# Reordering of the per-graph node pipeline: message and affinity sums, deferred NMP stores, a split plain aggregate, and first weight loads moved into the node phase

A Trainium2 kernel in Tile, reviewed for correctness before it was run.

## The reference

~~~python
import numpy as np
import jax
import jax.numpy as jnp
def _softmax(x, axis=-1):
    return jax.nn.softmax(x, axis=axis)
def _gelu(x):
    return jax.nn.gelu(x, approximate=True)
def _silu(x):
    return jax.nn.silu(x)
def _sigmoid(x):
    return jax.nn.sigmoid(x)
def _layernorm(x, axis=-1, eps=1e-5):
    m = jnp.mean(x, axis=axis, keepdims=True)
    v = jnp.var(x, axis=axis, keepdims=True)
    return (x - m) / jnp.sqrt(v + eps)
def _scatter_add(tgt, idx, src, axis=0):
    return tgt.at[idx].add(src)
def _segment_sum(src, seg, n):
    return jax.ops.segment_sum(src, seg, n)
kernel_name = 'mk_adj_preln_d1_adj_256_d506c4'
def setup_inputs(seed: int = 0):
    np.random.seed(seed)
    _w = jnp.asarray
    def _rec_inputs():
        import jax
        import jax.numpy as jnp
        _gk = jax.random.key(seed)
        x = 7.22e-05 + 1 * jax.random.normal(jax.random.fold_in(_gk, 1), (32, 512, 256), jnp.float32)
        _a = jax.random.bernoulli(jax.random.fold_in(_gk, 2), 0.015625, (32, 512, 512))
        _a = jnp.logical_or(_a, jnp.swapaxes(_a, -1, -2))
        _a = jnp.logical_or(_a, jnp.eye(512, dtype=bool))
        _af = _a.astype(jnp.float32)
        adj = _af
        return x, adj
    x, adj = _rec_inputs()
    def _L0_gnn_setup():
        import jax, jax.numpy as jnp
        import numpy as np
        from jax import lax
        DIM = 256
        EPS = 1e-05
        def _bn(h, g, b, m, v):
            scale = g / jnp.sqrt(v + EPS)
            return h * scale[None, :, None] + (b - m * scale)[None, :, None]
        def _conv1d(h, w, pad):
            return lax.conv_general_dilated(h, w, window_strides=(1,), padding=[(pad, pad)], dimension_numbers=('NCH', 'OIH', 'NCH'))
        key = jax.random.key(seed)
        ks = jax.random.split(key, 16)
        bs, n, d = (16, 2048, DIM)
        s = 0.05
        return {'x': jax.random.normal(ks[0], (bs, n, d), jnp.float32), 'mask': jnp.ones((bs, n, n), jnp.float32), 'w_se': jax.random.normal(ks[1], (3, d), jnp.float32) * s, 'b_se': jnp.zeros((3,), jnp.float32), 'conv1_w': jax.random.normal(ks[2], (d, d, 1), jnp.float32) * s, 'bn1_g': jnp.ones((d,), jnp.float32), 'bn1_b': jnp.zeros((d,), jnp.float32), 'bn1_m': jnp.zeros((d,), jnp.float32), 'bn1_v': jnp.ones((d,), jnp.float32), 'conv2_w': jax.random.normal(ks[3], (d, d, 17), jnp.float32) * s, 'bn2_g': jnp.ones((d,), jnp.float32), 'bn2_b': jnp.zeros((d,), jnp.float32), 'bn2_m': jnp.zeros((d,), jnp.float32), 'bn2_v': jnp.ones((d,), jnp.float32), 'w_msg': jax.random.normal(ks[4], (d, d), jnp.float32) * s, 'b_msg': jnp.zeros((d,), jnp.float32), 'w_ih': jax.random.normal(ks[5], (3 * d, 2 * d), jnp.float32) * s, 'b_ih': jnp.zeros((3 * d,), jnp.float32), 'w_hh': jax.random.normal(ks[6], (3 * d, d), jnp.float32) * s, 'b_hh': jnp.zeros((3 * d,), jnp.float32)}
    _L0_gnn_all = _L0_gnn_setup()
    _L0_gnn_in = {k: v for k, v in _L0_gnn_all.items() if k in ('w_se', 'b_se', 'conv1_w', 'bn1_g', 'bn1_b', 'bn1_m', 'bn1_v', 'conv2_w', 'bn2_g', 'bn2_b', 'bn2_m', 'bn2_v', 'w_msg', 'b_msg', 'w_ih', 'b_ih', 'w_hh', 'b_hh', )}
    del _L0_gnn_all
    return {
        "x": x,
        "adj": adj,
        "L0_gnn_w_se": _L0_gnn_in["w_se"],
        "L0_gnn_b_se": _L0_gnn_in["b_se"],
        "L0_gnn_conv1_w": _L0_gnn_in["conv1_w"],
        "L0_gnn_bn1_g": _L0_gnn_in["bn1_g"],
        "L0_gnn_bn1_b": _L0_gnn_in["bn1_b"],
        "L0_gnn_bn1_m": _L0_gnn_in["bn1_m"],
        "L0_gnn_bn1_v": _L0_gnn_in["bn1_v"],
        "L0_gnn_conv2_w": _L0_gnn_in["conv2_w"],
        "L0_gnn_bn2_g": _L0_gnn_in["bn2_g"],
        "L0_gnn_bn2_b": _L0_gnn_in["bn2_b"],
        "L0_gnn_bn2_m": _L0_gnn_in["bn2_m"],
        "L0_gnn_bn2_v": _L0_gnn_in["bn2_v"],
        "L0_gnn_w_msg": _L0_gnn_in["w_msg"],
        "L0_gnn_b_msg": _L0_gnn_in["b_msg"],
        "L0_gnn_w_ih": _L0_gnn_in["w_ih"],
        "L0_gnn_b_ih": _L0_gnn_in["b_ih"],
        "L0_gnn_w_hh": _L0_gnn_in["w_hh"],
        "L0_gnn_b_hh": _L0_gnn_in["b_hh"],
    }
def reference(x, adj, L0_gnn_w_se, L0_gnn_b_se, L0_gnn_conv1_w, L0_gnn_bn1_g, L0_gnn_bn1_b, L0_gnn_bn1_m, L0_gnn_bn1_v, L0_gnn_conv2_w, L0_gnn_bn2_g, L0_gnn_bn2_b, L0_gnn_bn2_m, L0_gnn_bn2_v, L0_gnn_w_msg, L0_gnn_b_msg, L0_gnn_w_ih, L0_gnn_b_ih, L0_gnn_w_hh, L0_gnn_b_hh):
    import jax
    import jax.numpy as jnp
    def _L0_gnn_ref(x, mask, w_se, b_se, conv1_w, bn1_g, bn1_b, bn1_m, bn1_v, conv2_w, bn2_g, bn2_b, bn2_m, bn2_v, w_msg, b_msg, w_ih, b_ih, w_hh, b_hh):
        import jax, jax.numpy as jnp
        import numpy as np
        from jax import lax
        DIM = 256
        EPS = 1e-05
        def _bn(h, g, b, m, v):
            scale = g / jnp.sqrt(v + EPS)
            return h * scale[None, :, None] + (b - m * scale)[None, :, None]
        def _conv1d(h, w, pad):
            return lax.conv_general_dilated(h, w, window_strides=(1,), padding=[(pad, pad)], dimension_numbers=('NCH', 'OIH', 'NCH'))
        d = x.shape[-1]
        xc = jnp.transpose(x, (0, 2, 1))
        h = _bn(_conv1d(xc, conv1_w, 0), bn1_g, bn1_b, bn1_m, bn1_v)
        h = jax.nn.relu(h)
        h = _bn(_conv1d(h, conv2_w, 8), bn2_g, bn2_b, bn2_m, bn2_v)
        x_conv = jnp.transpose(jax.nn.relu(h + xc), (0, 2, 1))
        s = x @ w_se.T + b_se
        sq = jnp.sum(s * s, axis=-1)
        dist = sq[:, :, None] + sq[:, None, :] - 2.0 * jnp.einsum('bnd,bmd->bnm', s, s)
        A = jnp.exp(-dist) * mask
        msg = jax.nn.relu(x @ w_msg.T + b_msg)
        x_nmp = jnp.einsum('bnm,bmd->bnd', A, msg)
        x_in = jnp.concatenate([x_conv, x_nmp], axis=-1)
        gi = x_in @ w_ih.T + b_ih
        gh = x @ w_hh.T + b_hh
        gi_r, gi_z, gi_n = (gi[..., :d], gi[..., d:2 * d], gi[..., 2 * d:])
        gh_r, gh_z, gh_n = (gh[..., :d], gh[..., d:2 * d], gh[..., 2 * d:])
        r = jax.nn.sigmoid(gi_r + gh_r)
        z = jax.nn.sigmoid(gi_z + gh_z)
        nn_ = jnp.tanh(gi_n + r * gh_n)
        return (1.0 - z) * nn_ + z * x
    h = jnp.maximum(_layernorm(x, axis=-1), 0.0)
    x = x + _L0_gnn_ref(h, adj, L0_gnn_w_se, L0_gnn_b_se, L0_gnn_conv1_w, L0_gnn_bn1_g, L0_gnn_bn1_b, L0_gnn_bn1_m, L0_gnn_bn1_v, L0_gnn_conv2_w, L0_gnn_bn2_g, L0_gnn_bn2_b, L0_gnn_bn2_m, L0_gnn_bn2_v, L0_gnn_w_msg, L0_gnn_b_msg, L0_gnn_w_ih, L0_gnn_b_ih, L0_gnn_w_hh, L0_gnn_b_hh)
    return x
~~~

## The kernel before

This version passed the check below.

Parts that the change does not touch are left out, as marked.

~~~python
from contextlib import ExitStack, contextmanager
from functools import partial
import numpy as np
import concourse.bass as bass
import concourse.tile as tile
from concourse import mybir
from concourse.masks import make_identity
from concourse._compat import with_exitstack
FP = mybir.dt.float32
AF = mybir.ActivationFunctionType
ALU = mybir.AluOpType
P = 128
LN_EPS = 1e-5
BN_EPS = 1e-5
VEC = ["b_ih", "b_hh", "bn1_g", "bn1_b", "bn1_m", "bn1_v", "bn2_g", "bn2_b", "bn2_m", "bn2_v"]
V = 64
L = 80
UNITS = L // 2
ROWS = 2 * UNITS
def dft_constants(taps, tokens):
    u = np.arange(L)[:, None]
    f = np.arange(1, UNITS)[None, :]
# ... lines 23 to 39 left out
    pieces, spans = [], []
    for r in range(0, len(rows), P):
        first, last = r // ROWS, (r + P - 1) // ROWS
        spans.append((max(0, first * V - taps // 2), min(tokens, last * V - taps // 2 + L)))
        pieces.append(rows[r : r + P, slice(*spans[-1])])
    groups = np.zeros((P, ROWS))
    for q in range(4):
# ... lines 47 to 64 left out
):
    nc = tc.nc
    B, N, D = x.shape
    KT = w2T.shape[1]
    PAD = KT // 2
    NS = w_seT.shape[1]
    DC = D // P
    NC = N // P
    G = 3 * D
    W = N // V
    GB = P // W
    NG = B // GB
    K3 = 3
    consts = ctx.enter_context(tc.tile_pool(name="consts", bufs=1))
    dram = ctx.enter_context(tc.tile_pool(name="dram", bufs=1, space=bass.MemoryType.DRAM))
    psum = ctx.enter_context(tc.tile_pool(name="psum", bufs=8, space=bass.MemoryType.PSUM))
    pools = {}
    outer = ExitStack()
    work = pools["work"] = outer.enter_context(tc.tile_pool(name="work", bufs=2, reuse_waits="tile"))
    early = outer.enter_context(tc.tile_pool(name="early", bufs=1, reuse_waits="tile"))
    wts = outer.enter_context(tc.tile_pool(name="wts", bufs=3, reuse_waits="tile"))
    def bank(name):
        return psum.tile([P, N], FP, tag="bank", name=name)
    X, ADJ, XN, HT, HQ, H1, MSG, A, NMP, ST, SL, SR = ({} for _ in range(12))
    XP, HP, NP, CP, YT, RZ, NT, OUT, AT, TS, MS = ({} for _ in range(11))
    def load_rows(dst, src, queue):
        for g in range(4):
            queue.dma_start(dst[32 * g : 32 * (g + 1)], src[64 * g : 64 * (g + 1)].rearrange("(e i) o -> i e o", e=DC))
    def load_x(b, queue=nc.sync):
        X[b] = pools["ahead" if b == GB else "first"].tile([P, NC, D], FP, tag="x", name=f"x_{b}", bufs=1 if b == GB else 3)
        queue.dma_start(X[b], x[b].rearrange("(c p) d -> p c d", p=P))
    ident = consts.tile([P, P], FP, name="ident")
    make_identity(nc, ident)
    minus_half = consts.tile([P, 8], FP, name="minus_half")
# ... lines 99 to 101 left out
    vec = consts.tile([P, ncol], FP, name="vec")
    nc.scalar.dma_start(vec, vecs)
    w1 = early.tile([P, DC, D], FP, name="w1")
    fwd = early.tile([P, 2 * L], FP, name="fwd")
    taps = early.tile([P, ROWS], FP, name="taps")
    back = consts.tile([P, back_np.shape[1]], FP, name="back")
    GC = G // P
    at, cols, n = {}, {}, 0
    for name in VEC:
        w = GC if name in ("b_ih", "b_hh") else DC
        cols[name] = slice(n, n + w)
        at[name] = vec[:, cols[name]]
        n += w
    brz = consts.tile([P, 2 * DC], FP, name="brz")
    vech = consts.tile([P, ncol], FP, name="vech")
    b_in, b_hn = (vech[:, cols[name]][:, 2 * DC :] for name in ("b_ih", "b_hh"))
    vec2 = early.tile([P, DC, ncol], FP, name="vec2")
    scale2, shift2 = (consts.tile([P, DC], FP, name=f"bn2_{k}") for k in ("scale", "shift"))
# ... lines 120 to 140 left out
    scale1, shift1 = (consts.tile([P, DC], FP, name=f"bn1_{k}") for k in ("scale", "shift"))
    row1 = [bank(f"row1_{i}") for i in range(2)]
    shift1_row = early.tile([P, D], FP, name="shift1_row")
# ... lines 144 to 148 left out
    def load_w1():
        t = W2P["w1"] = pools["gen"].tile([P, PI, D], FP, tag="w2p", name="w1_in", bufs=2)
# ... lines 151 to 158 left out
    wmsg = early.tile([P, DC, D + NS], FP, name="wmsg")
    bmsg = early.tile([P, D + NS], FP, name="bmsg")
    load_weights = [
        partial(nc.sync.dma_start, back, nc.inline_tensor(back_np, name="dft_back").ap()),
        partial(load_rows, wmsg[:, :, :D], w_msgT, nc.sync),
        partial(load_rows, wmsg[:, :, D:], w_seT, nc.sync),
        partial(nc.sync.dma_start, bmsg[:, :D], b_msg.to_broadcast([P, D])),
        partial(nc.sync.dma_start, bmsg[:, D:], b_se.rearrange("t o -> o t").to_broadcast([P, NS])),
        load_vectors,
        vectors,
    ]
    fl = early.tile([P, NC, 32], FP, name="fl")
    fr = early.tile([P, NC, 4, 32], FP, name="fr")
# ... lines 172 to 175 left out
    WD = dram.tile([ROWS, D * D + 4 * D], FP, name="wd")
    YD = [dram.tile([P, ROWS, D], FP, name=f"yd_{g}") for g in range(NG)]
    HD = [dram.tile([P, DC, N], FP, name=f"hd_{b}") for b in range(B)]
    ND = [dram.tile([P, DC, N], FP, name=f"nd_{b}") for b in range(B)]
    WS = [dram.tile([P, 7, 3, P], FP, name=f"ws_{k}") for k in range(K3)]
    QI = D // 4
    PI = 8
    SI = 4
    W2P, WST, STATS = {}, {}, {}
    def load_taps(gen, pc, queue=nc.gpsimd):
        t = W2P[pc] = gen.tile([P, PI, D], FP, tag="w2p", name=f"w2p_{pc}", bufs=2)
# ... lines 187 to 190 left out
    def weights_to_freq(gen, pc, i):
        per = N // D
        s = i % SI
        if s == 0:
            for q in range(4):
                WST[q] = gen.tile([ROWS, SI, D], FP, tag="wst", name=f"wst_{pc}_{i}_{q}", bufs=8)
        ps = []
        for q in range(4):
            p = bank(f"pw_{pc}_{i}_{q}")
            nc.tensor.matmul(p[:ROWS, :], taps[32 * q : 32 * q + KT, :],
                             W2P[pc][32 * q : 32 * q + KT, i : i + per, :], start=True, stop=True)
            ps.append(p)
        for q in range(4):
            dst = WST[q][:, s : s + per, :]
            src = ps[q][:ROWS, :].rearrange("r (i d) -> r i d", d=D)
            if (pc or i >= SI) and (q == 3 or (q == 1 and s == 0)):
                nc.vector.tensor_copy(dst, src)
            else:
                nc.scalar.copy(dst, src)
        if s + per == SI:
# ... lines 211 to 217 left out
    def statistics(b):
        stats = work.tile([P, NC, 6], FP, tag="stats", name=f"stats_{b}")
        mv = work.tile([P, NC, 2], FP, tag="mv", name=f"mv_{b}")
# ... lines 221 to 224 left out
        rstd = work.tile([P, NC], FP, tag="rstd", name=f"rstd_{b}")
# ... lines 226 to 228 left out
    def normalise(b, by_scalar=False):
        mv, rstd = STATS.pop(b)
        XN[b] = pools["first"].tile([P, NC, D], FP, tag="xn", name=f"xn_{b}", bufs=2)
        if by_scalar:
            shift = work.tile([P, NC], FP, tag="shift", name=f"shift_{b}")
            nc.vector.scalar_tensor_tensor(shift, mv[:, :, 0], -1.0, rstd, op0=ALU.mult, op1=ALU.mult)
        for c in range(NC):
            dst, src = by_half(XN[b][:, c, :]), halves(X[b][:, c, :])
            if by_scalar:
                nc.scalar.activation(dst, src, AF.Identity, bias=shift[:, c : c + 1], scale=rstd[:, c : c + 1])
            else:
                nc.vector.tensor_scalar(dst, src, mv[:, c, 0:1], rstd[:, c : c + 1], op0=ALU.subtract, op1=ALU.mult)
        del X[b]
    def transpose_h(b):
        HT[b] = work.tile([P, DC, N], FP, tag="hT", name=f"hT_{b}")
        for dc in range(DC):
            p = bank(f"phT_{b}_{dc}")
            for c in range(NC):
                nc.tensor.transpose(p[:, c * P : (c + 1) * P], XN[b][:, c, dc * P : (dc + 1) * P], ident)
            if b == 0 and dc > 0:
                nc.scalar.activation(HT[b][:, dc, :], p, AF.Relu)
            else:
                nc.vector.tensor_scalar(HT[b][:, dc, :], p, 0.0, None, op0=ALU.max)
        nc.sync.dma_start(HD[b], HT[b])
        del XN[b]
    def conv1(b):
        H1[b] = pools["first"].tile([P, NC, D], FP, tag="h1", name=f"h1_{b}", bufs=2)
# ... lines 256 to 266 left out
        if b % GB != GB - 1:
            del HT[b]
    def windows_to_freq(b, xf):
        w0 = (b % GB) * W
        per = 2
        for ic in range(DC):
            for c0 in range(0, NC, per):
# ... lines 274 to 277 left out
                w = w0 + 2 * c0
                nc.scalar.copy(xf[:, ic, :, w : w + 2 * per],
                               p[:, : per * 2 * L].rearrange("p (w f) -> p f w", f=L))
        del H1[b]
    WT, WSUM, BOTH = {}, {}, {}
    def load_unit(g, u, pool=wts):
        t = WT[g, u] = pool.tile([P, 2, DC, D], FP, tag="wt", name=f"wt_{g}_{u}")
        for k in range(2):
            nc.sync.dma_start(t[:, k], WD[2 * u + k, : D * D].rearrange("(p i o) -> p i o", i=DC, o=D))
    def sum_unit(pw, g, u):
        t = WSUM[g, u] = pw.tile([P, DC, D], FP, tag="wsum", name=f"wsum_{g}_{u}", bufs=2)
        nc.gpsimd.tensor_tensor(t, WT[g, u][:, 0], WT[g, u][:, 1], op=ALU.add)
    def factors_of(xf, u):
        return xf[:, :, 2 * u, :], xf[:, :, 2 * u + 1, :]
    def prepare(pw, g, u, xf):
        if (g, u) not in WT:
            load_unit(g, u)
        if u > 0:
            if (g, u) not in WSUM:
                sum_unit(pw, g, u)
            re, im = factors_of(xf, u)
            both = BOTH[g, u] = pw.tile([P, DC, P], FP, tag="both", name=f"both_{g}_{u}", bufs=2)
            nc.gpsimd.tensor_tensor(both, re, im, op=ALU.add)
    def product(pw, g, u, xf, later=None):
        if u > 0 and (g, u) not in BOTH or (g, u) not in WT:
            prepare(pw, g, u, xf)
        wt = WT.pop((g, u))
        re, im = factors_of(xf, u)
        wr, wi = wt[:, 0], wt[:, 1]
        y = pw.tile([P, 2, D], FP, tag="y", name=f"y_{g}_{u}", bufs=3)
        p = bank(f"py_{g}_{u}")
        k1, k2 = p[:, :D], p[:, D:]
        if u == 0:
            terms = [(k1, re, wr), (k2, im, wi)]
        else:
            both, wsum = BOTH.pop((g, u)), WSUM.pop((g, u))
            k3 = bank(f"py2_{g}_{u}")[:, :D]
# ... lines 315 to 319 left out
        if u == 0:
            nc.scalar.copy(y_re, halves(k1))
            nc.scalar.copy(y_im, halves(k2))
        else:
            nc.scalar.copy(y_re, halves(k1))
            nc.scalar.mul(y_im, halves(k1), -2.0)
            nc.vector.tensor_sub(y_re, y_re, halves(k2))
            nc.vector.tensor_add(y_im, y_im, halves(k3))
        store = partial(nc.scalar.dma_start, YD[g][:, 2 * u : 2 * u + 2, :], y)
        if later is None:
            store()
        else:
            later.append(store)
    def load_adj(b):
        ADJ[b] = pools["nodes"].tile([P, N // 32, P], FP, tag="adj", name=f"adj_{b}", bufs=2)
# ... lines 335 to 337 left out
    def load_h(b):
        HT[b] = work.tile([P, DC, N], FP, tag="hT", name=f"hT2_{b}")
# ... lines 340 to 344 left out
    def by_chunks(b):
        HQ[b] = work.tile([P, DC, N], FP, tag="hq", name=f"hq_{b}", bufs=2)
        for ic in range(DC):
            nc.scalar.copy(chunks(HQ[b][:, ic, :]), by_chunk(HT[b][:, ic, :]))
        del HT[b]
    def message(b, halves=range(2)):
        if 0 in halves:
            MSG[b] = pools["nodes"].tile([P, NC, D], FP, tag="msg", name=f"msg_{b}", bufs=3)
            ST[b] = pools["nodes"].tile([P, 2, NC, NS], FP, tag="st", name=f"st_{b}", bufs=2)
        hq = HQ[b]
        h = NC // 2
        for c0 in (h * k for k in halves):
            m = MSG[b][:, c0 : c0 + h, :]
            for j in range(h):
                c = c0 + j
# ... lines 360 to 366 left out
        if 1 in halves:
            del HQ[b]
    def features(b):
        st = ST.pop(b)
        nc.vector.tensor_mul(st[:, 1], st[:, 0], st[:, 0])
# ... lines 372 to 376 left out
    def factors(b):
        p = bank(f"psl_{b}")
        nc.tensor.transpose(p[:, :P], fl.rearrange("p c k -> p (c k)"), ident)
        t = SL[b] = pools["nodes"].tile([P, P], FP, tag="sl", name=f"sl_{b}", bufs=2)
        nc.scalar.copy(t, p[:, :P])
        p = bank(f"psr_{b}")
        for c in range(NC):
            nc.tensor.transpose(p[:, c * P : (c + 1) * P], fr[:, c].rearrange("p g k -> p (g k)"), ident)
        t = SR[b] = pools["nodes"].tile([P, N], FP, tag="sr", name=f"sr_{b}", bufs=2)
        nc.scalar.copy(by_chunk(t), chunks(p))
    def turn(b, mcs):
        for mc in mcs:
            at = AT[b, mc] = pools["nodes"].tile([P, N], FP, tag="at", name=f"at_{b}_{mc}", bufs=2)
            nc.vector.transpose(at.rearrange("p (j k) -> p j k", k=32), ADJ[b][:, :, 32 * mc : 32 * (mc + 1)])
        if NC - 1 in mcs:
            del ADJ[b]
    def exponents(b):
        A[b] = pools["nodes"].tile([P, NC, N], FP, tag="A", name=f"A_{b}", bufs=2)
        sl, sr = SL.pop(b), SR.pop(b)
        pd = [bank(f"pd_{b}_{mc}") for mc in range(NC)]
        for mc in range(NC):
            rows = slice(32 * mc, 32 * mc + 3 * NS)
            nc.tensor.matmul(pd[mc], sl[rows, :], sr[rows, :], start=True, stop=True)
        for mc in range(NC):
            nc.scalar.activation(A[b][:, mc, :], pd[mc], AF.Exp)
    def masked(b, mcs):
        for mc in mcs:
            nc.vector.tensor_mul(A[b][:, mc, :], A[b][:, mc, :], AT.pop((b, mc)))
    H = N // 2
    def quads(t, width):
        return [t[:, 2 * k : 2 * k + 2, width * j : width * (j + 1)] for k in range(2) for j in range(2)]
    def affinity_sums(b):
        b11, b12, b21, b22 = quads(A[b], H)
        t = TS[b] = pools["nodes"].tile([P, 3, 2, H], FP, tag="ts", name=f"ts_{b}", bufs=1)
        sub = ALU.subtract
        nc.gpsimd.tensor_tensor(t[:, 0], b22, b12, op=sub)
        nc.gpsimd.tensor_tensor(b12, b12, b11, op=sub)
        nc.gpsimd.tensor_tensor(t[:, 1], b22, b12, op=sub)
        nc.gpsimd.tensor_tensor(t[:, 2], b21, t[:, 1], op=sub)
    def message_sums(b):
        a11, a21, a12, a22 = quads(MSG[b], P)
        t = MS[b] = pools["nodes"].tile([P, 3, 2, P], FP, tag="ms", name=f"ms_{b}", bufs=1)
        sub = ALU.subtract
        nc.gpsimd.tensor_tensor(t[:, 0], a11, a21, op=sub)
        nc.gpsimd.tensor_tensor(a21, a21, a22, op=ALU.add)
        nc.gpsimd.tensor_tensor(t[:, 1], a21, a11, op=sub)
        nc.gpsimd.tensor_tensor(t[:, 2], a12, t[:, 1], op=sub)
    def aggregate(b):
        NMP[b] = work.tile([P, DC, N], FP, tag="nmp", name=f"nmp_{b}", bufs=1)
        for dc in range(DC):
            p = bank(f"pn_{b}_{dc}")
            for mc in range(NC):
                nc.tensor.matmul(p, MSG[b][:, mc, dc * P : (dc + 1) * P], A[b][:, mc, :],
                                 start=(mc == 0), stop=(mc == NC - 1))
            nc.scalar.copy(NMP[b][:, dc, :], p)
        del MSG[b], A[b]
    def aggregate7(b):
        m11, s1, m12, m22 = quads(MSG.pop(b), P)
        b11, t1, b21, b22 = quads(A.pop(b), H)
        (s3, s2, s4), (t3, t2, t4) = ([t[:, n] for n in range(3)] for t in (MS.pop(b), TS.pop(b)))
        nmp = NMP[b] = work.tile([P, DC, N], FP, tag="nmp", name=f"nmp_{b}", bufs=1)
        c11, c12, c21, c22 = (nmp[:, i, H * j : H * (j + 1)] for i in range(2) for j in range(2))
        p1 = pools["nodes"].tile([P, H], FP, tag="p7", name=f"p7_{b}", bufs=2)
        def add_product(bk, left, right, first):
            for k in range(2):
                nc.tensor.matmul(bk, left[:, k, :], right[:, k, :], start=(first and k == 0), stop=(k == 1),
                                 skip_group_check=True)
        x, y, z = (bank(f"pn{k}_{b}")[:, :H] for k in range(3))
        add_product(x, m11, b11, True)
        nc.scalar.copy(p1, x)
        add_product(y, s2, t2, True)
        nc.scalar.copy(c12, y)
        add_product(z, s1, t1, True)
        nc.scalar.copy(c21, z)
        add_product(x, m12, b21, False)
        nc.scalar.copy(c11, x)
        add_product(y, s3, t3, False)
        nc.scalar.copy(c22, y)
        nc.vector.tensor_add(c12, c12, p1)
        nc.vector.tensor_add(c22, c22, p1)
        nc.vector.tensor_add(c22, c22, c21)
        add_product(z, s4, b22, False)
        nc.vector.tensor_add(c12, c12, z)
        add_product(y, m22, t4, False)
        nc.vector.tensor_add(c21, p1, y)
    def save_nmp(b):
        nc.scalar.dma_start(ND[b], NMP.pop(b))
    Q1, Q6, Q2, Q7, Q5, Q4, Q3 = range(7)
    B11, B12, B21, B22 = range(4)
    def combine_weights():
        steps = []
        for k, src in enumerate((w_hhT, w_ihT[D:], w_ihT[:D])):
            w, t = (pools["sums"].tile([P, n, 3 * P], FP, tag=f"w{n}", name=f"w{n}_{k}", bufs=m) for n, m in ((4, 1), (7, 2)))
            rows = w.rearrange("p (c h) m -> p c (h m)", c=DC)
            load = (partial(nc.sync.dma_start, rows, src.rearrange("(c p) m -> p c m", p=P)) if k == 1 else
                    partial(load_rows, rows, src, nc.sync))
            if k == 0:
                steps.append([])
            steps[-1].append(load)
            if k > 0:
                steps.append([])
            a11, a21, a12, a22 = (
                w[:, 2 * c : 2 * c + 2].rearrange("p h m -> p (h m)").rearrange("p (g i o) -> p g i o", i=2, o=32)[:, :, i]
# ... lines 480 to 486 left out
            ):
                steps.append([partial(nc.gpsimd.tensor_tensor, q[dst], x1, x2, op=op)])
                if kept:
                    steps[-1].append(partial(nc.scalar.copy, q[kept[0]], kept[1]))
            steps[-1].append(partial(nc.sync.dma_start, WS[k], t.rearrange("p q (g o) -> p q g o", o=P)))
        return steps
    def load_combined(sw, q0, q1):
        for k in range(K3):
            nc.gpsimd.dma_start(sw[:, k, q0:q1], WS[k][:, q0:q1])
    def load_pair(p, queue=nc.sync):
        YT[p] = [pools["ops"].tile([P, len(spans), D], FP, tag="yt", name=f"yt_{p}_{j}", bufs=4) for j in range(2)]
        HP[p] = pools["ops"].tile([P, 8, N], FP, tag="hp", name=f"hp_{p}")
        NP[p] = pools["ops"].tile([P, 7, N], FP, tag="np", name=f"np_{p}")
# ... lines 500 to 507 left out
    def load_pair_x(p):
        XP[p] = []
        for b in (2 * p, 2 * p + 1):
            t = pools["work"].tile([P, N // 32, D // 4], FP, tag="x", name=f"xb_{b}", bufs=3)
            for g in range(4):
                nc.sync.dma_start(t[32 * g : 32 * (g + 1)], quarter(x[b], g))
            XP[p].append(t)
    def quarter(src, g):
        return src[:, 64 * g : 64 * (g + 1)].rearrange("(j t) d -> t j d", t=32)
    def operands(t, keep):
        t3 = 7 if keep else B12
        return [t[:, i, :] for i in (B11, 5, B21, t3, 4, 6, B22)]
    def sums(t, keep):
        t3 = 7 if keep else B12
        sub = ALU.subtract
        for dst, a, b in ((4, B12, B11), (5, B22, 4), (6, B21, 5), (t3, B22, B12)):
            nc.gpsimd.tensor_tensor(t[:, dst, :], t[:, a, :], t[:, b, :], op=sub)
    def inverse(p):
        CP[p] = pools["ops"].tile([P, 7, N], FP, tag="cp", name=f"cp_{p}")
        for j in range(2):
            for oc in range(DC):
                bk = bank(f"pc2_{2 * p + j}_{oc}")
                n = 0
                for c, (t0, t1) in enumerate(spans):
                    nc.tensor.matmul(bk[:, t0:t1], YT[p][j][:, c, oc * P : (oc + 1) * P], back[:, n : n + t1 - t0],
                                     start=(c == 0), stop=(c == len(spans) - 1), skip_group_check=True)
                    n += t1 - t0
                xc = CP[p][:, 2 * oc + j, :]
                nc.vector.scalar_tensor_tensor(xc, bk, scale2[:, oc : oc + 1], HP[p][:, 2 * oc + j, :],
                                               op0=ALU.mult, op1=ALU.add)
                nc.scalar.activation(xc, xc, AF.Relu, bias=shift2[:, oc : oc + 1], scale=1.0)
        del YT[p]
    def into(bk, q, o, ks, terms, first, t=slice(0, N)):
        for i, k in enumerate(ks):
            nc.tensor.matmul(bk[:, t], sw[:, k, q, o, :], terms[k][q][:, t], start=(first and i == 0), stop=(i == len(ks) - 1),
                             skip_group_check=True)
    def temp(role, name):
        return pools["late"].tile([P, N], FP, tag=role, name=f"{role}_{name}", bufs=2)
    def gates_rz(p, terms, between, outs=range(2)):
        if 0 in outs:
            RZ[p] = pools["late"].tile([P, 2 * DC, 2, N], FP, tag="rz", name=f"rz_{p}", bufs=1)
# ... lines 549 to 587 left out
    def last_z(p, terms):
        d, o, ks = RZ[p], 1, range(K3)
        def gated(src, other, i, j, t=slice(0, N)):
            z, g = d[:, DC + i, j, t], DC + i
            if other is not None:
                nc.vector.tensor_add(z, other[:, t], src[:, t])
                src = z
# ... lines 595 to 597 left out
        def turned(i, j, t=slice(0, N)):
            dst, (js, half) = d[:, i, j, t], places(i, t)
            nc.vector.tensor_mul(dst, dst, d[:, DC + i, j, t])
            if (p, j) not in OUT:
                OUT[p, j] = pools["late"].tile([P, N // 32, D // 4], FP, tag="o", name=f"o_{p}_{j}", bufs=2)
# ... lines 603 to 643 left out
    def gate_n(p, terms, last):
        rz, o = RZ[p], 2
        NT[p] = nt = pools["late"].tile([P, DC, 2, N], FP, tag="nt", name=f"nt_{p}", bufs=2)
# ... lines 647 to 651 left out
        def scaled(bk, other, other_i, i, j):
            n = nt[:, i, j, :]
            if other is None:
                nc.vector.scalar_tensor_tensor(n, bk, b_hn[:, i : i + 1], rz[:, i, j, :], op0=add, op1=mul)
            else:
                nc.vector.scalar_tensor_tensor(n, bk, b_hn[:, i : i + 1], other, op0=add, op1=add)
                nc.vector.tensor_mul(n, n, rz[:, i, j, :])
# ... lines 659 to 690 left out
        for i, j in ((0, 0), (1, 1), (1, 0), (0, 1)):
            (nc.gpsimd if last else nc.vector).tensor_tensor(rz[:, i, j, :], HP[p][:, 2 * i + j, :], nt[:, i, j, :],
                                                             op=ALU.subtract)
            if last and j == 0:
                early_out(p, i, j)
            elif not last:
                blend(p, i, j, nc.gpsimd if p == B // 2 - 2 and i != j else nc.vector)
    def early_out(p, i, j):
        if (i, j) == (0, 0):
            OUT[p] = pools["work"].tile([P, N // 32, D // 4], FP, tag="x", name=f"on_{p}", bufs=3)
# ... lines 701 to 703 left out
        if i != j:
            (nc.gpsimd if j else nc.vector).tensor_tensor(XP[p][j], XP[p][j], o, op=ALU.add)
    def blend(p, i, j, engine):
        n, d = NT[p][:, i, j, :], RZ[p][:, i, j, :]
        engine.tensor_tensor(d, d, RZ[p][:, DC + i, j, :], op=ALU.mult)
        engine.tensor_tensor(n, n, d, op=ALU.add)
    def to_tokens(p, j, dc, src=None):
        if (p, j) not in OUT:
            OUT[p, j] = pools["late"].tile([P, N // 32, D // 4], FP, tag="o", name=f"o_{p}_{j}", bufs=2)
        nc.vector.transpose(OUT[p, j][:, :, 32 * dc : 32 * (dc + 1)], (NT[p][:, dc, j, :] if src is None else src).rearrange("p (j k) -> p j k", k=32))
    def finish(p, j):
        for dc in range(DC):
            to_tokens(p, j, dc)
        nc.vector.tensor_add(XP[p][j], XP[p][j], OUT.pop((p, j)))
        store(p, j, [nc.sync])
    def store(p, j, queues, t=slice(0, N)):
        js = slice(t.start // 32, t.stop // 32)
        for g in range(4):
            queues[g % len(queues)].dma_start(quarter(out[2 * p + j], g)[:, js], XP[p][j][32 * g : 32 * (g + 1), js])
    def spread(todo, i, n):
        return todo[len(todo) * i // n : len(todo) * (i + 1) // n]
    def first_part(g, freq, between, left=()):
        b0, b1 = g * GB, (g + 1) * GB
        for b in range(b0, b0 + 3):
            if b not in X and (g == 0 or b == b0):
                load_x(b)
        if g == 0:
            t = XN[b0] = pools["first"].tile([P, NC, D], FP, tag="xn", name="rows", bufs=2)
# ... lines 732 to 737 left out
            bn1_row(1, shift1, ones, diags)
        if b0 not in STATS:
            statistics(b0)
        normalise(b0)
# ... lines 742 to 745 left out
        def fill():
            for step in left.pop(0) if left else ():
                step()
        if g > 0:
# ... lines 750 to 759 left out
        for b in range(b0, b1):
            if b + 3 < b1:
                load_x(b + 3, nc.sync if b < 3 else nc.gpsimd)
            if b == b0:
                conv1(b)
                one, two = between(0) if g == 0 else ([], [])
                for step in one:
                    step()
                fill()
                if g == 0:
                    transpose_h(b + 1)
                    statistics(b + 2)
                    normalise(b + 2)
                else:
                    normalise(b + 2)
                    transpose_h(b + 1)
                fill()
                xf, last_two = freq(g), two
                continue
            if g == 0:
                slots = last_two if b == b0 + 1 else between(b - b0)
                def slot():
                    for step in slots.pop(0) if slots else ():
                        step()
                if b == b0 + 1:
# ... lines 785 to 802 left out
                if b == b1 - 1:
                    by_chunks(b)
                    load_h(b0 + 1)
                windows_to_freq(b - 1, xf)
                slot()
                continue
# ... lines 809 to 814 left out
            one, two = between(b - b0)
            conv1(b)
            if b == b1 - 1:
                load_h(b0)
            for step in one:
                step()
            windows_to_freq(b - 1, xf)
            for step in two:
                step()
        if g > 0:
            by_chunks(b1 - 1)
            load_h(b0 + 1)
        windows_to_freq(b1 - 1, xf)
        by_chunks(b0)
        return xf
    @contextmanager
    def phase(*names, bufs=1):
        with ExitStack() as stack:
            for name in names:
                pools[name] = stack.enter_context(tc.tile_pool(name=name, bufs=bufs, reuse_waits="tile"))
            yield
    with tc.tile_pool(name="freq", bufs=1) as fpool:
        def freq_tile(g):
            return fpool.tile([P, DC, L, P], FP, tag="xf", name=f"xf_{g}")
        with phase("first", "gen"):
            gen = pools["gen"]
            per = N // D
            steps = [partial(weights_to_freq, gen, pc, i) for pc in range(QI // PI) for i in range(0, PI, per)]
            X[0] = pools["first"].tile([P, NC, D], FP, tag="x", name="x_0", bufs=3)
            for c in range(NC):
                (nc.sync if c % 2 == 0 else nc.scalar).dma_start(X[0][:, c, :], x[0, c * P : (c + 1) * P, :])
            load_w1()
            load_x(1)
            load_taps(gen, 0, nc.sync)
            nc.scalar.dma_start(taps, nc.inline_tensor(taps_np, name="dft_taps").ap())
            nc.scalar.dma_start(fwd, nc.inline_tensor(fwd_np, name="dft_fwd").ap())
            def between(b):
                if 1 <= b <= len(load_weights):
                    load_weights[b - 1]()
                n = (2, 0, *(3 if b in (6, 11) else 2 for b in range(2, GB)))[b]
                mine = [[steps.pop(0)] for _ in range(n)]
                if b % 2 == 0 and b // 2 + 1 < QI // PI:
                    mine[b > 0].insert(0, partial(load_taps, gen, b // 2 + 1))
                return (mine[0], mine[1:]) if b == 0 else mine
            with tc.manual_schedule():
                xf = first_part(0, freq_tile, between)
                for u in range(2):
                    load_unit(0, u)
        LEFT = 4
        def nodes(g, xf, units, last, following=()):
            b1 = (g + 1) * GB
            pw = pools["pw"]
            todo = [b1 - 1] + list(range(g * GB, b1 - 1))
            loads = [u for u in (*units, *following) if (g, u) not in WT]
            stores = []
            def load_units(n):
                for _ in range(n):
                    if loads:
                        load_unit(g, loads.pop(0))
            def flush():
                while stores:
                    stores.pop(0)()
            def multiply(u):
                product(pw, g, u, xf, stores)
                if u + 2 in units:
                    prepare(pw, g, u + 2, xf)
                load_units(1)
            load_adj(todo[0])
            load_adj(todo[1])
            load_units(3 - sum((g, u) in WT for u in units))
            load_h(todo[3])
            message(todo[0])
            features(todo[0])
            message(todo[1], [0])
            factors(todo[0])
            message(todo[1], [1])
            turn(todo[0], [0, 1])
            features(todo[1])
            exponents(todo[0])
            by_chunks(todo[2])
            masked(todo[0], [0, 1])
            turn(todo[0], [2, 3])
            masked(todo[0], [2, 3])
            affinity_sums(todo[0])
            prepare(pw, g, units[1], xf)
            for i, b in enumerate(todo):
                mine = spread(units, i, last) if i < last else []
                more = todo[i + 1 : i + 5]
                seven = i <= last
                if g + 1 < NG and i == GB // 2:
                    load_x(b1)
                if g + 1 < NG and i == 3 * GB // 4:
                    statistics(b1)
                if len(more) > 1:
                    load_adj(more[1])
                if len(more) > 3:
                    load_h(more[3])
                if seven:
                    message_sums(b)
                if more:
                    factors(more[0])
                flush()
                for u in mine[:1]:
                    multiply(u)
                if len(more) > 1:
                    message(more[1])
                    flush()
                    features(more[1])
                if more:
                    turn(more[0], [0, 1])
                    exponents(more[0])
                    masked(more[0], [0, 1])
                for u in mine[1:2]:
                    multiply(u)
                if more:
                    turn(more[0], [2, 3])
                    masked(more[0], [2, 3])
                if seven:
                    aggregate7(b)
                else:
                    aggregate(b)
                if more and i + 1 <= last:
                    affinity_sums(more[0])
                flush()
                for u in mine[2:]:
                    multiply(u)
                save_nmp(b)
                if len(more) > 2:
                    by_chunks(more[2])
            flush()
        with phase("pw", "ahead"):
            with phase("nodes"):
                with tc.manual_schedule():
                    nodes(0, xf, range(UNITS - LEFT), GB, range(UNITS - LEFT, UNITS - LEFT + 2))
            with phase("first", "sums"):
                combine = combine_weights()
                def between(b):
                    if b == GB - 3:
                        for u in range(3):
                            load_unit(1, u)
                    two = [partial(sum_unit, pools["pw"], 1, b - GB + 3)] if b > GB - 3 else []
                    return combine[b - 1] if 0 < b <= len(combine) else [], two
                pw, (u0, u1, u2, u3) = pools["pw"], range(UNITS - LEFT, UNITS)
                left = [[partial(load_unit, 0, u2, pools["sums"])],
                        [partial(prepare, pw, 0, u1, xf), partial(product, pw, 0, u0, xf), partial(prepare, pw, 0, u2, xf)],
                        [partial(product, pw, 0, u1, xf), partial(load_unit, 0, u3)],
                        [partial(prepare, pw, 0, u3, xf), partial(product, pw, 0, u2, xf)],
                        [partial(product, pw, 0, u3, xf)]]
                prepare(pw, 0, u0, xf)
                with tc.manual_schedule():
                    xf = first_part(1, freq_tile, between, left)
            with phase("nodes"):
                with tc.manual_schedule():
                    nodes(1, xf, range(UNITS), GB - 3)
    outer.close()
    with phase("late"), phase("sw"), phase("ops", bufs=2), phase("work"), tc.manual_schedule():
        pairs = B // 2
        sw = pools["sw"].tile([P, K3, 7, 3, P], FP, name="sw")
        load_pair(0, nc.gpsimd)
        load_combined(sw, 0, 2)
        sums(HP[0], True)
        sums(NP[0], False)
        load_combined(sw, 2, 7)
        inverse(0)
        sums(CP[0], False)
        for p in range(pairs):
            more = p + 1 < pairs
            if more:
                load_pair(p + 1)
            terms = [operands(HP[p], True), operands(NP[p], False), operands(CP[p], False)]
            def between(i):
                if p > 0:
                    finish(p - 1, i)
                if i == 1:
                    load_pair_x(p)
                    if more:
                        sums(HP[p + 1], True)
                        sums(NP[p + 1], False)
            if more:
                gates_rz(p, terms, between)
                inverse(p + 1)
                sums(CP[p + 1], False)
                gate_n(p, terms, False)
            else:
                gates_rz(p, terms, between, [0])
                gate_n(p, terms, True)
                last_z(p, terms)
def kernel(**inputs):
# ... lines 1003 to 1023 left out
    args = [
        nc.dram_tensor(f"in_{name}_dram", v.shape, _mybir.dt.from_np(v.dtype), kind="ExternalInput").ap()
        for name, v in arrays.items()
    ]
    args.append(
        nc.dram_tensor("out_dram", arrays["x"].shape, _mybir.dt.from_np(arrays["x"].dtype), kind="ExternalOutput").ap()
# ... lines 1030 to 1035 left out
~~~

## The change

The change reorders the instructions of `nodes` so that GpSimd, ScalarE and TensorE wait less on each other. Message sums for the next graph are issued right after the current aggregate, and `by_chunks` moves behind the exponentials. The NMP store is deferred to the next flush, and the plain aggregate is split so that its first half runs ahead of the next graph's exponentials. The first weight units are loaded at the start of the node phase instead of at the end of the first part.

~~~diff
--- before.py
+++ after.py
@@ -420,17 +420,19 @@
         nc.gpsimd.tensor_tensor(t[:, 0], a11, a21, op=sub)
         nc.gpsimd.tensor_tensor(a21, a21, a22, op=ALU.add)
         nc.gpsimd.tensor_tensor(t[:, 1], a21, a11, op=sub)
         nc.gpsimd.tensor_tensor(t[:, 2], a12, t[:, 1], op=sub)
-    def aggregate(b):
-        NMP[b] = work.tile([P, DC, N], FP, tag="nmp", name=f"nmp_{b}", bufs=1)
-        for dc in range(DC):
+    def aggregate(b, dcs=range(2)):
+        if 0 in dcs:
+            NMP[b] = work.tile([P, DC, N], FP, tag="nmp", name=f"nmp_{b}", bufs=1)
+        for dc in dcs:
             p = bank(f"pn_{b}_{dc}")
             for mc in range(NC):
                 nc.tensor.matmul(p, MSG[b][:, mc, dc * P : (dc + 1) * P], A[b][:, mc, :],
                                  start=(mc == 0), stop=(mc == NC - 1))
             nc.scalar.copy(NMP[b][:, dc, :], p)
-        del MSG[b], A[b]
+        if DC - 1 in dcs:
+            del MSG[b], A[b]
     def aggregate7(b):
         m11, s1, m12, m22 = quads(MSG.pop(b), P)
         b11, t1, b21, b22 = quads(A.pop(b), H)
         (s3, s2, s4), (t3, t2, t4) = ([t[:, n] for n in range(3)] for t in (MS.pop(b), TS.pop(b)))
@@ -857,10 +859,8 @@
                     mine[b > 0].insert(0, partial(load_taps, gen, b // 2 + 1))
                 return (mine[0], mine[1:]) if b == 0 else mine
             with tc.manual_schedule():
                 xf = first_part(0, freq_tile, between)
-                for u in range(2):
-                    load_unit(0, u)
         LEFT = 4
         def nodes(g, xf, units, last, following=()):
             b1 = (g + 1) * GB
             pw = pools["pw"]
@@ -879,69 +879,77 @@
                 if u + 2 in units:
                     prepare(pw, g, u + 2, xf)
                 load_units(1)
             load_adj(todo[0])
+            load_units(3 - sum((g, u) in WT for u in units))
             load_adj(todo[1])
-            load_units(3 - sum((g, u) in WT for u in units))
             load_h(todo[3])
             message(todo[0])
             features(todo[0])
+            message_sums(todo[0])
             message(todo[1], [0])
             factors(todo[0])
             message(todo[1], [1])
-            turn(todo[0], [0, 1])
             features(todo[1])
             exponents(todo[0])
             by_chunks(todo[2])
+            turn(todo[0], [0, 1])
             masked(todo[0], [0, 1])
             turn(todo[0], [2, 3])
             masked(todo[0], [2, 3])
+            prepare(pw, g, units[1], xf)
             affinity_sums(todo[0])
-            prepare(pw, g, units[1], xf)
             for i, b in enumerate(todo):
                 mine = spread(units, i, last) if i < last else []
                 more = todo[i + 1 : i + 5]
                 seven = i <= last
+                def bring():
+                    if len(more) > 1:
+                        message(more[1])
+                        flush()
+                        features(more[1])
                 if g + 1 < NG and i == GB // 2:
                     load_x(b1)
                 if g + 1 < NG and i == 3 * GB // 4:
                     statistics(b1)
                 if len(more) > 1:
                     load_adj(more[1])
                 if len(more) > 3:
                     load_h(more[3])
-                if seven:
-                    message_sums(b)
                 if more:
                     factors(more[0])
                 flush()
+                if i == 0:
+                    bring()
                 for u in mine[:1]:
                     multiply(u)
-                if len(more) > 1:
-                    message(more[1])
-                    flush()
-                    features(more[1])
+                if i > 0:
+                    bring()
+                if not seven:
+                    aggregate(b, [0])
                 if more:
                     turn(more[0], [0, 1])
                     exponents(more[0])
+                    if len(more) > 2:
+                        by_chunks(more[2])
                     masked(more[0], [0, 1])
-                for u in mine[1:2]:
+                for u in mine[1:2] if more else mine[1:]:
                     multiply(u)
                 if more:
                     turn(more[0], [2, 3])
                     masked(more[0], [2, 3])
                 if seven:
                     aggregate7(b)
                 else:
-                    aggregate(b)
+                    aggregate(b, [1])
+                flush()
+                stores.append(partial(save_nmp, b))
                 if more and i + 1 <= last:
+                    message_sums(more[0])
                     affinity_sums(more[0])
-                flush()
-                for u in mine[2:]:
-                    multiply(u)
-                save_nmp(b)
-                if len(more) > 2:
-                    by_chunks(more[2])
+                if more:
+                    for u in mine[2:]:
+                        multiply(u)
             flush()
         with phase("pw", "ahead"):
             with phase("nodes"):
                 with tc.manual_schedule():
~~~

## The check

The check is the build for the chip, then a run in the instruction-level simulator with its race detector on. The run must end, and the outputs must be finite and agree with the reference within bounds. The ways it can end:

A. it passes
B. a data race: two accesses to the same memory (SBUF, PSUM or DRAM) that nothing orders, a PSUM bank conflict among them
C. a semaphore race: a wait that different increments can meet, or an increment or clear that is not ordered with a wait and can change what the wait sees
D. deadlock or hang: instructions wait on each other for ever, whether the build finds the cycle, the simulator stops, or the run times out
E. NaN or inf turns up in an output or on the way
F. wrong values: finite, but they differ from the reference by more than the check allows
G. a read of memory that was never written or still holds another tile's data, or an access out of bounds
H. the build refuses the kernel: no space, an operand or instruction that the hardware rules do not allow, or a check of the builder such as low-precision accumulation
I. the chip stops the program with an error

## The review, before the run

The block runs under `tc.manual_schedule()`, so each engine follows code order and Tile supplies the semaphores. The main risk is therefore slots: a tile first written before the last access of its slot's former owner has been issued. The constants are GB=16, NG=2, NC=4, DC=2. `nodes(0)` has 36 units with `last`=16, and `nodes(1)` has 40 units with `last`=13.

**`y` (bufs=3, stores deferred).** This is the tightest ring.
- On an ordinary trip the top `flush()` empties the list. Then come one product, the flush in `bring`, one product, the flush after the aggregate, and the `mine[2:]` products. `mine` has at most 4 units (trip 12 of group 1), so at most 2 are pending.
- Trip 0 calls `bring()` before the product, so 2 are pending.
- On trip 15 of group 0, `more` is empty. `bring()` then does not flush, and `mine[1:]` runs in full. `spread` gives units 33, 34 and 35, so exactly three `y` tiles are pending.
- Unit 32's store was issued on trip 14 by the flush after `aggregate7`. Three tiles fit three slots, and the next flush precedes any fourth.

**`nmp` (bufs=1, store deferred).** `stores.append(partial(save_nmp, b))` comes after the flush, and the next trip's top `flush()` issues it. That precedes both `aggregate7` and the early `aggregate(b, [0])`. The closing `flush()` covers the last graph of each group, so every `ND[b]` is written before the late phase. The partial binds `b` by value.

**`ms` and `ts` (bufs=1).** `message_sums(more[0])` and `affinity_sums(more[0])` follow `aggregate7(b)`, which makes the last reads of the former tiles. The guard `i + 1 <= last` selects the same graphs as the old `if seven`. Graphs 14 and 15 of group 1 keep unmodified `MSG` and `A` for the plain aggregate.

**`msg` (bufs=3), `A` (bufs=2).** On trip i, messages i, i+1 and i+2 are live. Message i-1 was released by its aggregate. The split aggregate keeps `A[b]` while `exponents(more[0])` fills the second slot. `del MSG[b], A[b]` runs only with the second half.

**`hT` and `hq` (bufs=2).** The top of trip i loads h for i+4 while i+3 is live; i+2 was consumed on the previous trip. `by_chunks(more[2])` then takes the `hq` slot of i+1, whose message is already issued. In the prelude, `HQ` for `todo[2]` is made before trip 0's `bring()`.

**`fl`/`fr` (single copies).** `factors(more[0])` still precedes `features(more[1])` on every trip, including the early `bring()` at i=0. The prelude keeps `factors(todo[0])` before `features(todo[1])`.

**`at` and `adj` (bufs=2).** Turn and mask still alternate in pairs. The `ADJ` tile for graph i is finished before the tile for i+2 is loaded.

**Weight units (`wt` bufs=3, `wsum` and `both` bufs=2).** With the two preloads gone, `load_units(3 - ...)` loads units 0, 1 and 2. Each `multiply(u)` pops one, prepares u+2, which is already loaded, and loads one more. Group 0 ends with 36 and 37 held, as before. Group 1 enters with three units loaded and loads none. `WD` is a tracked DRAM tile that later unit loads already read from this phase.

**PSUM.** The split aggregate opens and closes a whole accumulation group in each bank, so no group straddles other work. Live banks stay well under eight: four for `exponents`, three for `aggregate7`.

**Python and numerics.** `bring` reads the current `more`, because it is called within its own trip. `for u in mine[1:2] if more else mine[1:]` parses as intended, and every unit is multiplied once. No arithmetic or summation order changes. No new tag or larger tile appears, so space is unchanged.

The place that deserves least trust is the `y` ring on the last trip of `nodes(0)`, full at three of three.

Chances: A 92%, B 1.5%, C 0.5%, D 3%, E 0.5%, F 1%, G 0.5%, H 0.8%, I 0.2%.

Forecast: A

## The result

The version passed the check. It also gave the right result on a Trainium2 chip.

## An earlier try

An earlier version of this change deadlocked:

~~~text
DeadlockException: Deadlock detected!
Tile y_1_39_8059 (needed by I-8068, InstTensorCopy from kernel.py::324) is waiting for a slot of tag 'y' of pool 'pw' (bufs=3); all of that tag's slots are held by y_1_36_7913, y_1_37_7984, y_1_38_8046.
If the tiles on a line above must be live at the same time, raise bufs= for their tag or give some of them another tag.
  line 1037, in kernel: with _tile.TileContext(nc) as tc:
~~~

From that version to this one:

~~~diff
--- before.py
+++ after.py
@@ -899,18 +899,19 @@
             prepare(pw, g, units[1], xf)
             affinity_sums(todo[0])
             for i, b in enumerate(todo):
                 mine = spread(units, i, last) if i < last else []
                 more = todo[i + 1 : i + 5]
                 seven = i <= last
                 def bring():
                     if len(more) > 1:
                         message(more[1])
+                        flush()
                         features(more[1])
                 if g + 1 < NG and i == GB // 2:
                     load_x(b1)
                 if g + 1 < NG and i == 3 * GB // 4:
                     statistics(b1)
                 if len(more) > 1:
                     load_adj(more[1])
                 if len(more) > 3:
                     load_h(more[3])
@@ -934,18 +935,19 @@
                 for u in mine[1:2] if more else mine[1:]:
                     multiply(u)
                 if more:
                     turn(more[0], [2, 3])
                     masked(more[0], [2, 3])
                 if seven:
                     aggregate7(b)
                 else:
                     aggregate(b, [1])
+                flush()
                 stores.append(partial(save_nmp, b))
                 if more and i + 1 <= last:
                     message_sums(more[0])
                     affinity_sums(more[0])
                 if more:
                     for u in mine[2:]:
                         multiply(u)
             flush()
         with phase("pw", "ahead"):
~~~

## Which parts matter

Each of these was run through the same check:

- the change without its part at lines 861 to 884 (from `for u in range(2):`) of the kernel before: passed the check

## Why

The version passed, and the earlier try shows where the margin lay. `y` has three slots (`bufs=3`), and each tile stays held until its store, which `flush()` issues, has finished. `tc.manual_schedule()` keeps the written order, so the number of unflushed products decides whether this ring locks at build time.

**The `y` ring, group 1, trip 12.** With `units=range(40)` and `last=13`, `spread` gives `40*12//13 = 36` to `40*13//13 = 40`. Trip 12 therefore has four units, 36 to 39; trips 0 to 11 have three each.

In the earlier try, the only flush in that trip was the one at the top. In code order came the products of 36, 37, 38 and 39, and only then the stores, at the top flush of trip 13. The waiter is the first write to `y_1_39`; counted from the marker before it, line 324 is `nc.scalar.copy(y_re, halves(k1))`. It needs one of the stores of 36 to 38 to free a slot, and all three stand after it. The message names exactly these tiles.

The passing version restores two flushes. The one in `bring` issues the store of 36 before product 37. The one after `aggregate7(b)` issues the store of 37 before products 38 and 39. At most two are pending.

By count, either flush alone would hold this trip at three or fewer. The two were added together, so neither was run alone.

**The `y` ring, group 0, trip 15.** Here `36*15//16 = 33`, so units 33, 34 and 35 are multiplied. `more` is empty, so `bring` does not flush. Three tiles fill three slots, and the flush after `aggregate7(b)` follows. A fourth unit there would have locked in the same way (not run).

**The `nmp` slot (`bufs=1`).** The store is now deferred by `stores.append(partial(save_nmp, b))`. The next trip's top `flush()` issues it before `aggregate(b, [0])` or `aggregate7(b)` writes the next tile. Without that flush, the one in `bring` would still issue it in time on trips 0 to 13; on trips 14 and 15, where `bring` does not flush, the first write of the new tile would stand before the store that frees the slot (not run). The closing `flush()` saves the last graph.

**The split aggregate.** `if 0 in dcs` creates the tile once. Without the guard, the second call would make a new tile, and the store would read its unwritten half (not run). `if DC - 1 in dcs` keeps `MSG[b]` and `A[b]` for that second call. Each half opens and closes its own group in its own bank through `start=(mc == 0), stop=(mc == NC - 1)`.

**`ms` and `ts` (`bufs=1`).** `message_sums(more[0])` and `affinity_sums(more[0])` stand after `aggregate7(b)`, whose matmuls make the last reads of the old tiles. Placed before it, their first writes would wait for a release later in the code (not run). The guard `i + 1 <= last` picks the same graphs as `seven` on the next trip, so the plain aggregate still gets unmodified operands.

**Feature tiles.** `fl` and `fr` are single copies. `factors(more[0])` comes before `bring()` on every trip, trip 0 included, so they are read before `features(more[1])`.

**Weight loads.** With the preloads gone, `load_units(3 - sum((g, u) in WT for u in units))` brings in units 0 to 2 of group 0, which fills the `wt` ring of three. The run that left out lines 861 to 884 also passed, so the pass does not depend on this part.

The evidence does not settle whether the new order is faster.

## On a chip

The chip run gave the right result, so correctness on silicon is answered for that one run; speed and repeated runs are not shown. The Trainium skill, page "PSUM — Partial Sum Buffer", says that two engines in one bank and quadrant at once raise an error rather than stall, so the reordered bank use rests on the generated waits, and nothing shown stresses them under other timings.

## The review in hindsight

The forecast of A was right. The step that decided it was the count of pending `y` tiles against three slots. "`mine` has at most 4 units (trip 12 of group 1), so at most 2 are pending" names the very trip on which the earlier try locked, and it rests on the two flushes that were missing there.

The review also found the other tight trip, units 33 to 35 on trip 15 of group 0, and showed that the flush of trip 14 cleared unit 32 first. Its closing line puts least trust in that trip, at three of three. That is the fullest state in this version, but trip 12 of group 1 depends more on the flushes: with neither of the two, it needs a fourth slot. The review did not say what would happen if they went.

The `nmp`, `ms` and `ts` checks were made by code order against the release, which is the right test. The passing run bears out the weight-load check; the run that left that part out shows that the pass does not depend on it.

## What to carry to other kernels

When stores are deferred into a list, count the tiles written between flushes on every trip against `bufs`, and take the trip with the most work: an uneven split such as 40 units over 13 trips gives one trip a fourth unit. Removing or moving a flush under a fixed schedule can put a tile's first write before the store that frees its slot, which is a deadlock at build time if both are on the same engine. Count the trips where a conditional flush is skipped separately.
